# A change to a kernel

A Trainium2 kernel in raw Bass. Each change is traced through the code before it is run; then its result is given, and at the end why.

## The inputs

From the reference program:

~~~python
kernel_name = 'mk_xattn_ffn_d1_seqx_r8_18c863'
~~~

The reference program's inputs, by name, type and shape:

~~~text
x: float32 [8, 128, 512]
ctx_4096: float32 [8, 128, 512]
mask_1x1xSxS2_bk0: bool [1, 1, 128, 128]
L0_xattn_Wq: float32 [512, 4096]
L0_xattn_Wk: float32 [512, 1024]
L0_xattn_Wv: float32 [512, 1024]
L0_xattn_Wo: float32 [4096, 512]
L0_ffn_w1: float32 [1376, 512]
L0_ffn_w2: float32 [1376, 512]
L0_ffn_w3: float32 [512, 1376]
~~~

## The kernel

This version passes the check below. Parts that the changes do not touch are left out, as marked.

~~~python
import numpy as np
import concourse.bass as bass
import concourse.mybir as mybir
B, S, D = 8, 128, 512
TOK = B * S
KT = D // 128
NKV, G, DH = 8, 4, 128
NQ = NKV * G
HID = 1376
# ... lines 10 to 15 stand in the diff
EPS = 1e-5
# ... lines 17 to 20 left out
def nf4_constants():
    code = np.array(NF4_CODE, np.float32)
    bounds = (code[:-1] + code[1:]) * np.float32(0.5)
    steps = []
    for i in range(15):
        d = np.float32(code[i + 1] - code[i])
        for c in (d, np.nextafter(d, np.float32(9)), np.nextafter(d, np.float32(-9))):
            if np.float32(code[i] + c) == code[i + 1]:
                steps.append(float(c))
# ... lines 30 to 36 stand in the diff
    BOUNDS, STEPS = nf4_constants()
    ctx = ExitStack()
    with ctx:
        def sem(name):
            return ctx.enter_context(nc.semaphore(name))
        def sb(name, shape, dt=f32, where=ctx):
            return where.enter_context(nc.sbuf_tensor(name, shape, dt))
        y = sb("y", [128, B, D])
        tab = sb("tab", [128, 3, 128])
        mt8 = sb("mt8", [128, S], u8)
        maskf = sb("maskf", [128, S])
        nomask = sb("nomask", [128, S])
        keep = sb("keep", [128, S])
        csq = sb("csq", [128, 2, S])
# ... lines 51 to 59 left out
        nfv = sb("nfv", [128, CH])
        nfa = sb("nfa", [128, CH])
# ... lines 62 to 64 left out
        nfr = sb("nfr", [128, CH // BLK])
        stage = sb("stage", [128, 4, 512])
        nrm = sb("nrm", [128, 2, D])
# ... lines 68 to 72 left out
        xh = sb("xh", [128, KT, TOK], f32r)
        xl = sb("xl", [128, KT, TOK], f32r)
        with ExitStack() as ffn:
            hh = sb("hh", [128, HT, TOK], f32r, ffn)
            hl = sb("hl", [128, HT, TOK], f32r, ffn)
            with ExitStack() as down:
                w3l = sb("w3l", [128, HT, D], f32r, down)
            sg = sb("sg", [128, 2, 512], f32, ffn)
            hf = sb("hf", [128, 2, 512], f32, ffn)
# ... lines 82 to 87 left out
        qT = sb("qT", [128, 2, G, 512])
# ... lines 89 to 95 left out
        wch, wcl = [wch0, wch1], [wcl0, wcl1]
# ... lines 97 to 101 left out
        with ExitStack() as context:
            cth = sb("cth", [128, KT, TOK], f32r, context)
            ctl = sb("ctl", [128, KT, TOK], f32r, context)
        with ExitStack() as loop:
# ... lines 106 to 111 stand in the diff
        wol1 = sb("wol1", [128, G, D], f32r)
        woh, wol = [woh0, woh1], [wol0, wol1]
        ks_d = nc.dram_tensor("ks_scratch", (NKV, 2, 128, 512), f32, kind="Internal").ap()
        vs_d = nc.dram_tensor("vs_scratch", (NKV, 2, 128, B // 2, DH), f32, kind="Internal").ap()
        dq12 = nc.dram_tensor("dq12_scratch", (128, 2 * NFW), f32, kind="Internal").ap()
        dq3 = nc.dram_tensor("dq3_scratch", (128, NFW), f32, kind="Internal").ap()
        bank = [ctx.enter_context(nc.psum_tensor(f"bank{i}", [128, 512], f32)) for i in range(5)]
        avp = ctx.enter_context(nc.psum_tensor("avp", [128, 2, 512], f32))
        trp = ctx.enter_context(nc.psum_tensor("trp", [128, 512], f32))
        prj, prj2, lgp = [bank[0], bank[1]], [bank[2], bank[3]], bank[4]
        trg = [trp, lgp]
        tab_in, mask_in, x_in = sem("tab_in"), sem("mask_in"), sem("x_in")
        piece_in = [sem(f"piece_in{i}") for i in range(4)]
        early_in = [sem(f"early_in{i}") for i in range(8)]
        piece_hi, piece_lo, piece_lo_dve = sem("piece_hi"), sem("piece_lo"), sem("piece_lo_dve")
        k_out = [sem(f"k_out{i}") for i in range(8)]
# ... lines 128 to 130 left out
        nf_in, nf_max, nf_norm, nf_above = sem("nf_in"), sem("nf_max"), sem("nf_norm"), sem("nf_above")
        nf_acc, nf_scaled, nf_out = sem("nf_acc"), sem("nf_scaled"), sem("nf_out")
        consts, masks, mask_count = sem("consts"), sem("masks"), sem("mask_count")
        ln_var, ln_guess, ln_step = sem("ln_var"), sem("ln_guess"), sem("ln_step")
        xn_done, xt_done, xt_hi, xt_lo = sem("xn_done"), sem("xt_done"), sem("xt_hi"), sem("xt_lo")
        proj_done, cs_done, roped = sem("proj_done"), sem("cs_done"), sem("roped")
# ... lines 137 to 142 left out
        out_done, y_done = sem("out_done"), sem("y_done")
        wt_done, wt_hi, wt_lo = sem("wt_done"), sem("wt_hi"), sem("wt_lo")
        gate_done, silu_done, h_done, h_hi, h_lo = (sem("gate_done"), sem("silu_done"), sem("h_done"), sem("h_hi"),
                                                    sem("h_lo"))
        mask_step = sem("mask_step")
        down_done, final_done, stored = sem("down_done"), sem("final_done"), sem("stored")
        block = ctx.enter_context(nc.Block())
        def wait(eng, what, value):
            if not isinstance(value, int) or value > 0:
                eng.wait_ge(what, value)
        NSTEP = NKV * B
        NUNIT = NKV * 2 * G
        AHEAD = 6
        def unit_parts(u):
# ... lines 157 to 207 stand in the diff
        def wt_bank(n):
            return prj[n % 2] if n < 2 else trg[n % 2]
# ... lines 210 to 212 left out
        def _(sp):
            def piece(n, src, slot):
# ... lines 215 to 234 stand in the diff
                part = products(ru, slot)
                sp.dma_start(sw[0:64, slot, :], part[64:128, 1, :]).then_inc(swapped[slot], 16)
                sp.dma_start(sw[64:128, slot, :], part[0:64, 1, :]).then_inc(swapped[slot], 16)
            def query_swap(u):
                if u < NUNIT:
# ... lines 240 to 274 stand in the diff
                    for i in range(8):
                        wait(sp, k_out[i], 32)
# ... lines 277 to 290 left out
            def head_piece(p):
                kv, i = p // 8, p % 8
                if kv < NKV - 1:
                    src = wq_d[(kv + 1) * 4 + i] if i < 4 else wo_d[(kv + 1) * 4 + i - 4]
                    piece(32 + p, src, p % 4)
            def head(kv):
                last = kv == NKV - 1
                j = 8 * kv
                head_piece(j + 3)
# ... lines 300 to 311 stand in the diff
                head_piece(j + 5)
# ... lines 313 to 322 left out
                if not last:
                    wait(sp, logits_done, j + 8)
                    sp.dma_start(kcur[:, 1, :], ks_d[kv + 1, 1]).then_inc(k_in[1], 16)
                head_piece(j + 9)
                query_swap(j + AHEAD + 6)
# ... lines 328 to 338 stand in the diff
                wait(sp, wt_done, n - 3)
                col = (n % 2) * NFW + (n // 2) * D
                sp.dma_start(stage[:, n % 4, :], dq12[:, col:col + D]).then_inc(piece_in[n % 4], 16)
            sp.dma_start(kcur[:, 1, :], ks_d[0, 1]).then_inc(k_in[1], 16)
# ... lines 343 to 365 stand in the diff
            for b in range(B):
                wait(sp, final_done, b + 1)
                sp.dma_start(out_d[b], y[:, b, :]).then_inc(stored, 16)
            wait(sp, stored, 16 * B)
        @block.tensor
        def _(pe):
            def three(out, pairs):
                n = len(pairs)
                for i, (wh, wl, mh, ml) in enumerate(pairs):
                    nc.tensor.matmul(out, wh, mh, start=i == 0, stop=False)
                    nc.tensor.matmul(out, wh, ml, start=False, stop=False)
                    last = nc.tensor.matmul(out, wl, mh, start=False, stop=i == n - 1)
                return last
            def transpose4(out, src, p=128):
                for i in range(4):
                    last = nc.tensor.transpose(out[0:p, i * 128:(i + 1) * 128], src(i), tab[:, 2, :])
                return last
# ... lines 383 to 393 left out
            def out_unit(j):
# ... lines 395 to 400 left out
                wh, wl = woh[kv % 2], wol[kv % 2]
                for g in range(G):
                    ah, al = ath[:, slot, g * 128:(g + 1) * 128], atl[:, slot, g * 128:(g + 1) * 128]
                    nc.tensor.matmul(o, ah, wh[:, g, :], start=g == 0, stop=False)
# ... lines 405 to 435 stand in the diff
                    split(pe, 20 + 4 * c)
                wait(pe, v_copied, v - 1)
# ... lines 438 to 443 stand in the diff
                    q_unit(u)
# ... lines 445 to 545 left out
            def down(b, n, o):
# ... lines 547 to 550 left out
                return nc.tensor.matmul(o, al, w3h[0:p, n, :], start=False, stop=n == HT - 1)
            outs = [prj[0], prj[1], prj2[0], prj2[1]]
            w3_transposes(0)
# ... lines 554 to 561 stand in the diff
                        last.then_inc(down_done, 1)
                if n < HT - 2:
# ... lines 564 to 570 left out
        def _(act):
            def nf_above_bound(c, i):
                if i == 0:
                    act.wait_ge(nf_norm, c + 1)
                n = 15 * c + i
                wait(act, nf_acc, n - 1)
                nc.scalar.activation(nfp[:, n % 2, :], nf_bufs(c)[0][:, :], ACT.Sign, bias=bnd[:, i:i + 1])\
                    .then_inc(nf_above, 1)
            def high(n):
# ... lines 580 to 584 left out
                else:
                    kv = (n - 32) // 8
                    if n % 8 < 4:
                        hi = flat(wqh[:, slot, :, :])
                        act.wait_ge(proj_done, NK + 8 * kv + 5 + slot)
                    else:
                        hi = woh[(kv + 1) % 2][:, slot, :]
                        act.wait_ge(*((out_done, 8 * kv) if kv > 0 else (vproj_done, 16)))
# ... lines 593 to 617 stand in the diff
                act.wait_ge(logits_done, j + 1)
# ... lines 619 to 622 left out
            def head(kv):
                last = kv == NKV - 1
                for b in range(B):
# ... lines 626 to 632 stand in the diff
                        weights(j + 2)
                    act.wait_ge(at_done, j + 1)
# ... lines 635 to 641 stand in the diff
                        token_hi(0)
# ... lines 643 to 652 left out
            def token_hi(b):
                act.wait_ge(xt_done, B + b + 1)
                nc.scalar.activation(xh[:, :, b * 128:(b + 1) * 128],
                                     xt_bank(b).rearrange("p (k t) -> p k t", k=KT), ACT.Copy).then_inc(xt_hi, 1)
            def silu(n):
# ... lines 658 to 663 stand in the diff
                head(kv)
# ... lines 665 to 668 left out
            for n in range(len(UNITS)):
                t, half = UNITS[n]
# ... lines 671 to 676 left out
                if n > 3 and half == 0 and t < HT - 1:
# ... lines 678 to 686 stand in the diff
                act.wait_ge(wt_done, m + 1)
                if n == 0:
                    act.wait_ge(gate_done, 2 * HT)
# ... lines 690 to 693 left out
        def _(dve):
            def as_f32(ap):
                return ap.bitcast(f32)
            def blocks(ap):
                return ap.rearrange("p (b e) -> p b e", e=BLK)
            def spread(ap):
                return ap.rearrange("p (b o) -> p b o", o=1).to_broadcast([128, CH // BLK, BLK])
            def nf_prepare(c):
                dve.wait_ge(nf_in, 16 * c + 16)
                wait(dve, nf_scaled, c - 1)
                wait(dve, nf_norm, c)
                top = nfm[:, c % 2, :]
                nc.vector.tensor_reduce(top, blocks(nf_bufs(c)[0][:, :]), axis=AX.X, op=ALU.max,
                                        apply_absolute_value=True).then_inc(nf_max, 1)
                dve.wait_ge(nf_max, 3 * c + 1)
                nc.vector.scalar_tensor_tensor(nfg[:, :], top, 0.0, top, ALU.is_equal, ALU.add).then_inc(nf_max, 1)
                dve.wait_ge(nf_max, 3 * c + 2)
                nc.vector.reciprocal(nfr[:, :], nfg[:, :]).then_inc(nf_max, 1)
            def nf_add(c, i):
# ... lines 713 to 722 stand in the diff
                    op = nc.vector.scalar_tensor_tensor(acc[:, :], nfp[:, n % 2, :], STEPS[i], acc[:, :],
                                                        ALU.mult, ALU.add)
                op.then_inc(nf_acc, 1)
# ... lines 726 to 733 left out
            nc.vector.memset(ones[:, :], 1.0).then_inc(consts, 1)
            nc.vector.memset(vcur[:, :, :], 1.0).then_inc(consts, 1)
            for i in range(15):
# ... lines 737 to 766 stand in the diff
                last.then_inc(ln_step, 1)
# ... lines 768 to 788 left out
            def normalise(b, to):
                nc.vector.tensor_scalar(to[:, b % 2, :], y[:, b, :], mv[:, b, 0:1], rstd[:, b:b + 1],
                                        ALU.subtract, ALU.mult).then_inc(xn_done, 1)
            def token_lo(b, round, src):
                dve.wait_ge(xt_hi, 8 * round + b + 1)
# ... lines 794 to 844 stand in the diff
                    .then_inc(y_done, 1)
            def head(kv):
                last = kv == NKV - 1
                for b in range(B):
# ... lines 849 to 855 left out
                    nc.vector.tensor_tensor(
# ... lines 857 to 859 left out
                        ALU.mult).then_inc(an_done, 1)
# ... lines 861 to 876 stand in the diff
                    if last and b == 4:
                        dve.wait_ge(y_done, NSTEP - 5)
                        dve.wait_ge(roped, NK + NUNIT)
# ... lines 880 to 910 left out
            dve.wait_ge(y_done, NSTEP)
            ln_stats(4, range(6, B))
            for b in range(4, 6):
# ... lines 914 to 926 stand in the diff
                    token_lo(6, 1, xt_bank(6))
                    token_lo(7, 1, xt_bank(7))
# ... lines 929 to 931 left out
                if n > 3 and half == 0 and t < HT - 1:
# ... lines 933 to 947 stand in the diff
                                        ALU.subtract).then_inc(wt_lo, 1)
            outs = [prj[0], prj[1], prj2[0], prj2[1]]
# ... lines 950 to 953 left out
        def _(pool):
# ... lines 955 to 963 left out
            def first_low(n):
                pool.wait_ge(piece_hi, n + 1)
                hi, lo = parts(n)
                nc.gpsimd.tensor_tensor(lo, source(n)[0], hi.bitcast(f32), ALU.subtract).then_inc(piece_lo, 1)
# ... lines 968 to 971 left out
            def nf_blocks(buf, by):
                blocks = buf[:, :].rearrange("p (b e) -> p b e", e=BLK)
                return nc.gpsimd.tensor_tensor(blocks, blocks, by.rearrange("p (b o) -> p b o", o=1)
                                               .to_broadcast([128, CH // BLK, BLK]), ALU.mult)
            def nf_normalise(c):
                pool.wait_ge(nf_max, 3 * c + 3)
                nf_blocks(nf_bufs(c)[0], nfr[:, :]).then_inc(nf_norm, 1)
# ... lines 979 to 1000 stand in the diff
                if u < 8:
                    pool.wait_ge(k_out[u], 32)
# ... lines 1003 to 1005 left out
            for u in range(AHEAD):
                query_rope(u)
# ... lines 1008 to 1013 stand in the diff
                nc.gpsimd.tensor_tensor(part, part,
                                        maskf[:, :].rearrange("p (o t) -> p o t", o=1).to_broadcast([128, G, S]),
                                        ALU.mult).then_inc(weights_done, 1)
            def head(kv):
                last = kv == NKV - 1
# ... lines 1019 to 1037 stand in the diff
                        power(2, range(2, 4))
            mask(0)
            mask(1)
# ... lines 1041 to 1057 stand in the diff
    from concourse.bass_utils import run_bass_kernel_spmd
# ... lines 1059 to 1075 stand in the diff
    sign = np.where(np.arange(DH) < DH // 2, 1.0, -1.0)[:, None]
# ... lines 1077 to 1083 stand in the diff
    build(nc, *args, out)
    r = run_bass_kernel_spmd(nc, [arrays], core_ids=[0])
    return r.results[0]["out"]
~~~

## The check

Each version is built for the chip and then run in the instruction-level simulator with its race detector on. The run must end, and the outputs must be finite and agree with the reference within bounds. A version can fail by a data race, a semaphore race, a deadlock, NaN or inf, wrong values, a read of memory that it has not written, or a refusal by the build. The simulator fills memory that was never written with NaN and refuses most reads of bytes that still belong to an earlier tile.

## Change 1, to the kernel above

~~~diff
--- before.py
+++ after.py
@@ -10,6 +10,7 @@
 HT = -(-HID // 128)
 HLAST = HID - 128 * (HT - 1)
 BLK = 64
+W3_RUNS = [[(0, 5), (21, 27)], [(5, 11), (27, 32)], [(11, 16), (32, 38)], [(16, 21), (38, 43)]]
 NFW = 11 * D
 CH = 22 * BLK
 MULT, CAP = 0.08838834764831845, 30.0
@@ -30,7 +31,7 @@
                 break
     assert len(steps) == 15
     return [float(b) for b in bounds], steps
-def build(nc, x_d, ctx_t, wk_d, wv_d, wq_d, wo_d, nf_first, nf_rest, mask_t, table_d, out_d):
+def build(nc, x_d, ctx_t, wk_d, wv_d, wq_d, wo_d, nf_d, mask_t, table_d, out_d):
     from contextlib import ExitStack
     f32, f32r, u8 = mybir.dt.float32, mybir.dt.float32r, mybir.dt.uint8
     ALU, ACT, AX = mybir.AluOpType, mybir.ActivationFunctionType, mybir.AxisListType
@@ -106,6 +107,8 @@
             cs_loop = sb("cs_loop", [128, 2, 2, 512], f32, loop)
             nfx = sb("nfx", [128, CH], f32, loop)
         sb("ffn_place", [128, 6144])
+        with ExitStack() as ffn:
+            nfy = sb("nfy", [128, CH], f32, ffn)
         woh1 = sb("woh1", [128, G, D], f32r)
         with ExitStack() as start:
             cs_start = sb("cs_start", [128, 2, 2, 512], f32, start)
@@ -157,51 +160,51 @@
             return u // 8, u % 8 // 4, u % 4
         NK = 16
         WQ0, WO0 = 24, 28
+        FIRST_POOL = (0, 3, 6, 8, 10, 12, 14, 16, 18, 20, 22, 24, 26)
         NF_BUF = [nfa, nfv, nfx]
         def nf_bufs(c):
-            if c < 2:
+            if c == 0:
                 return nfv, nfa
-            if c > NKV + 1:
-                return nfa, nfv
-            return NF_BUF[2 * c % 3], NF_BUF[(2 * c + 1) % 3]
+            if c > NKV:
+                return [(nfa, nfy), (nfv, nfa), (nfy, nfv)][c - NKV - 1]
+            return NF_BUF[(2 * c - 4) % 3], NF_BUF[(2 * c - 3) % 3]
+        def nf_stored(c):
+            return 32 + 16 * c if c <= NKV else 32 * (c - NKV) + 32 + 16 * NKV
         def products(ru, slot):
             return (cs_start if ru < NK + AHEAD else cs_loop)[:, slot, :, :]
         def split(eng, n):
-            if isinstance(n, int) and n <= WO0:
-                wait(eng, piece_lo, (n + 1) // 2)
-                wait(eng, piece_lo_dve, n // 2)
+            if n <= WO0:
+                early_pool = len([m for m in range(n) if m in FIRST_POOL])
+                wait(eng, piece_lo, early_pool)
+                wait(eng, piece_lo_dve, n - early_pool)
             else:
-                eng.wait_ge(piece_lo, n - WO0 // 2)
+                eng.wait_ge(piece_lo, n - WO0 + len(FIRST_POOL))
         def source(n):
             if 4 <= n < 12:
                 return early[:, n - 4, :], early_in[n - 4], 16
             return stage[:, n % 4, :], piece_in[n % 4], 16 * (1 if n < 4 else n // 4 - 1)
         def parts(n):
-            k, c = n % 4, n // 4
-            if c in (0, 2):
-                return cth[:, k, c * 256:c * 256 + 512], ctl[:, k, c * 256:c * 256 + 512]
-            if c < 6:
-                i = {1: 0, 3: 1, 4: 0, 5: 1}[c]
-                return wch[i][:, k, :], wcl[i][:, k, :]
+            if 1 <= n <= 4 or 12 <= n < 16:
+                k, half = (n - 1, 0) if n <= 4 else (n - 12, 1)
+                return cth[:, k, half * 512:half * 512 + 512], ctl[:, k, half * 512:half * 512 + 512]
+            if n < 12:
+                kv = max(0, n - 4)
+                return wch[kv // 4][:, kv % 4, :], wcl[kv // 4][:, kv % 4, :]
+            k = n % 4
+            if n < WQ0:
+                return wch[n // 4 - 4][:, k, :], wcl[n // 4 - 4][:, k, :]
             return wqh[:, k, :, :].rearrange("p k n -> p (k n)"), wql[:, k, :, :].rearrange("p k n -> p (k n)")
         STAGED = 20
         UNITS = [(0, 0), (1, 0), (0, 1), (1, 1)] + [(t, half) for t in range(2, HT) for half in range(2)]
         def units_of(t):
             return UNITS.index((t, 1)) + 1
-        def nf_keys(u):
-            return range(9 * (u - 5) // 11, 9 * (u - 4) // 11) if u >= 5 else range(0)
         def nf_values(v):
-            if v < 4:
-                return 0, range(9 + 6 * v // 4, 9 + 6 * (v + 1) // 4)
-            return 1, range(15 * (v - 7) // 9, 15 * (v - 6) // 9) if v >= 7 else range(0)
+            return range(15 * v // 13, 15 * (v + 1) // 13) if v < 13 else range(0)
         def first_query(v):
             return {8: 0, 10: 1, 12: 2, 13: 3, 14: 4, 15: 5}.get(v)
         def nf_ffn(n):
-            chunk, m = (10, n - 2) if n < 10 else (11, n - 11)
-            return chunk, range(15 * m // 8, 15 * (m + 1) // 8) if 0 <= m < 8 else []
+            return [divmod(k, 15) for k in range(45 * (n - 2) // 21, 45 * (n - 1) // 21)] if n >= 2 else []
         def nf_head(kv, b):
-            if kv == 0:
-                return {0: [], 7: [12, 13, 14]}.get(b, [2 * b - 2, 2 * b - 1])
             if kv == NKV - 1:
                 return [[0, 1], [2, 3], [4, 5, 6], [7, 8], [9, 10], [11], [12], [13, 14]][b]
             return [[0, 1], [2, 3], [4, 5], [6, 7], [8, 9], [10, 11], [12], [13, 14]][b]
@@ -215,20 +218,34 @@
                 split(sp, n - 3)
                 sp.dma_start(stage[:, slot, :], src).then_inc(piece_in[slot], 16)
             def first_piece(n):
-                table, back = [(ctx_t, 0), (wk_d, 4), (ctx_t, 4), (wk_d, 8), (wv_d, 16), (wv_d, 16), (wq_d, WQ0)][n // 4]
                 if n >= 12:
                     split(sp, n - 3 if n >= 16 else n - 11)
+                if n >= 16:
+                    src = wv_d[n - 16] if n < WQ0 else wq_d[n - WQ0]
+                elif 1 <= n <= 4 or n >= 12:
+                    src = ctx_t[n - 1 if n <= 4 else n - 8]
+                else:
+                    src = wk_d[max(0, n - 4)]
                 dst, arrived, _ = source(n)
-                sp.dma_start(dst, table[n - back]).then_inc(arrived, 16)
-            def nf_load(src, c):
-                if 2 < c <= NKV + 1:
-                    sp.wait_ge(nf_out, 16 * (c - 1))
-                else:
-                    wait(sp, nf_above, 15 * c)
-                sp.dma_start(nf_bufs(c)[0][:, :], src).then_inc(nf_in, 16)
-            def nf_store(dst, c):
+                sp.dma_start(dst, src).then_inc(arrived, 16)
+            def nf_load(c):
+                if c == 1 or c == NKV + 1:
+                    sp.wait_ge(nf_above, 15 * c)
+                elif c > 1:
+                    sp.wait_ge(nf_out, nf_stored(c - 2))
+                sp.dma_start(nf_bufs(c)[0][:, :], nf_d[:, c * CH:(c + 1) * CH]).then_inc(nf_in, 16)
+            def nf_store(c):
                 sp.wait_ge(nf_scaled, c + 1)
-                sp.dma_start(dst, nf_bufs(c)[1][:, :]).then_inc(nf_out, 16)
+                acc = nf_bufs(c)[1]
+                if 1 <= c <= NKV:
+                    sp.dma_start(dq12[:, (c - 1) * CH:c * CH], acc[:, :]).then_inc(nf_out, 16)
+                    return
+                at = 0
+                for lo, hi in W3_RUNS[max(0, c - NKV)]:
+                    sp.dma_start(dq3[:, 0:4 * HID].rearrange("p (a e) -> p a e", a=2)[:, :, lo * BLK:hi * BLK],
+                                 acc[:, :].rearrange("p (a e) -> p a e", a=2)[:, :, at * BLK:(at + hi - lo) * BLK])\
+                        .then_inc(nf_out, 16)
+                    at += hi - lo
             def swap(ru, slot):
                 sp.wait_ge(cs_done, ru + 1)
                 wait(sp, roped, ru - 1)
@@ -240,35 +257,30 @@
                     swap(NK + u, u % 2)
             def k_store(u):
                 wait(sp, roped, u + 1)
-                c, half, kvl = u // 8, u % 8 // 4, u % 4
-                sp.dma_start(ks_d[4 * c + kvl, half], qT[:, u % 8 // 4, u % 4, :]).then_inc(k_out[u % 8], 16)
-            for n in range(12):
+                sp.dma_start(ks_d[u % 8, u // 8], qT[:, u % 8 // 4, u % 4, :]).then_inc(k_out[u % 8], 16)
+            for n in range(5):
                 first_piece(n)
+            sp.dma_start(tab[:, :, :], table_d).then_inc(tab_in, 16)
             sp.dma_start(mt8[:, :], mask_t).then_inc(mask_in, 16)
-            sp.dma_start(tab[:, :, :], table_d).then_inc(tab_in, 16)
-            for n in range(12, 16):
+            for n in range(5, 16):
                 first_piece(n)
             sp.dma_start(y[:, :, :], x_d.rearrange("b s d -> s b d")).then_inc(x_in, 16)
-            nf_load(nf_first[:, 0:CH], 0)
-            swap(0, 0)
-            swap(1, 1)
-            for n in range(16, 20):
-                first_piece(n)
-            k_store(0)
-            for u in range(2, NK):
+            nf_load(0)
+            for u in range(NK):
                 swap(u, u % 2)
-                k_store(u - 1)
-                if u in (9, 12):
-                    for n in (20, 21) if u == 9 else (22, 23):
-                        first_piece(n)
+                if u > 0:
+                    k_store(u - 1)
+                for n in {6: (16, 17), 7: (18, 19), 14: (20,), 15: (21, 22)}.get(u, ()):
+                    first_piece(n)
             k_store(NK - 1)
-            for n in range(24, 28):
+            for n in range(23, 28):
                 first_piece(n)
             for v in range(16):
-                if v == 4:
-                    nf_load(nf_first[:, CH:2 * CH], 1)
+                if v == 13:
+                    nf_load(1)
+                if v == 14:
+                    nf_store(0)
                 if v == 5:
-                    nf_store(dq3[:, 0:CH], 0)
                     for n in range(28, 32):
                         piece(n, wo_d[n - WO0], n % 4)
                 if v == 8:
@@ -300,12 +312,13 @@
                 if kv > 0:
                     wait(sp, av_done, j)
                     sp.dma_start(vcur[:, 4:8, 0:DH], vs_d[kv, 1]).then_inc(v_in[1], 16)
-                nf_store(dq3[:, CH:2 * CH] if kv == 0 else dq12[:, (kv - 1) * CH:kv * CH], kv + 1)
+                if kv > 0:
+                    nf_store(kv)
                 query_swap(j + AHEAD)
                 head_piece(j + 4)
                 query_swap(j + AHEAD + 1)
                 if not last:
-                    nf_load(nf_rest[:, kv * CH:(kv + 1) * CH], kv + 3)
+                    nf_load(kv + 2)
                 if not last:
                     wait(sp, logits_done, j + 4)
                     sp.dma_start(kcur[:, 0, :], ks_d[kv + 1, 0]).then_inc(k_in[0], 16)
@@ -328,11 +341,10 @@
                 head_piece(j + 10)
                 query_swap(j + AHEAD + 7)
                 if last:
-                    wait(sp, nf_out, 16 * 9)
+                    sp.wait_ge(nf_out, nf_stored(NKV - 1))
                     for n in range(4):
                         weights_in(n)
-                if last:
-                    nf_load(nf_first[:, 3 * CH:4 * CH], kv + 3)
+                    nf_load(NKV + 1)
             def weights_in(n):
                 if n < 4:
                     split(sp, 8 * NKV + 24)
@@ -343,23 +355,25 @@
             sp.dma_start(vcur[:, 4:8, 0:DH], vs_d[0, 1]).then_inc(v_in[1], 16)
             for p in range(3):
                 head_piece(p)
-            nf_load(nf_first[:, 2 * CH:3 * CH], 2)
             for kv in range(NKV):
                 head(kv)
-            nf_store(dq12[:, (NKV - 1) * CH:NKV * CH], NKV + 1)
-            wait(sp, nf_out, 16 * 10)
+            nf_store(NKV)
+            sp.wait_ge(nf_out, nf_stored(NKV))
+            nf_load(NKV + 2)
             for n in range(4, 2 * HT):
-                if n == 14:
-                    nf_load(nf_first[:, 4 * CH:5 * CH], 11)
-                if n == 16:
-                    nf_store(dq3[:, 2 * CH:3 * CH], 10)
+                if n == 15:
+                    nf_store(NKV + 1)
+                if n == 17:
+                    nf_load(NKV + 3)
                 weights_in(n)
-            nf_store(dq3[:, 3 * CH:4 * CH], 11)
-            wait(sp, nf_out, 16 * 12)
             w3v = dq3[:, 0:4 * HID].rearrange("p (i h) -> p i h", i=4)
             for n in range(HT):
                 m = 2 * HT + n
                 cols = 128 if n < HT - 1 else HLAST
+                if n in (2, 7):
+                    nf_store(NKV + 2 + n // 7)
+                if n in (2, 5, 8):
+                    sp.wait_ge(nf_out, nf_stored(NKV + 1 + n // 3))
                 wait(sp, wt_done, m - 3)
                 sp.dma_start(stage[:, m % 4, :].rearrange("p (i h) -> p i h", i=4)[:, :, 0:cols],
                              w3v[:, :, n * 128:n * 128 + cols]).then_inc(piece_in[m % 4], 16)
@@ -405,31 +419,35 @@
                     nc.tensor.matmul(o, ah, wl[:, g, :], start=False, stop=False)
                     last = nc.tensor.matmul(o, al, wh[:, g, :], start=False, stop=g == G - 1)
                 last.then_inc(out_done, 1)
+            def first_transposes(i):
+                pe.wait_ge(xn_done, i + 1)
+                wait(pe, xt_lo, i)
+                if i == 0:
+                    pe.wait_ge(masks, 2)
+                    pe.wait_ge(tab_in, 16)
+                transpose4(trp, lambda k: nrm[:, i % 2, k * 128:(k + 1) * 128]).then_inc(xt_done, 1)
             for u in range(NK):
-                c, half, kvl = u // 8, u % 8 // 4, u % 4
-                if u == 0:
-                    split(pe, 8)
-                if u == 4:
-                    split(pe, 12)
-                if u == 8:
-                    split(pe, 16)
+                half, kv = u // 8, u % 8
+                if u > 0:
+                    split(pe, 5 + u if half == 0 else 16)
                 wait(pe, cs_done, u - 1)
                 cs = slice(half * 512, (half + 1) * 512)
-                three(prj[u % 2][:, :], [(wch[c][:, k, kvl * 128:(kvl + 1) * 128], wcl[c][:, k, kvl * 128:(kvl + 1) * 128],
-                                          cth[:, k, cs], ctl[:, k, cs]) for k in range(KT)]).then_inc(proj_done, 1)
-                if u == 0:
+                wh, wl, o = wch[kv // 4][:, kv % 4, :], wcl[kv // 4][:, kv % 4, :], prj[u % 2][:, :]
+                for k in range(KT):
+                    if u == 0:
+                        split(pe, k + 2)
+                    ks = slice(k * 128, (k + 1) * 128)
+                    nc.tensor.matmul(o, wh[:, ks], cth[:, k, cs], start=k == 0, stop=False)
+                    nc.tensor.matmul(o, wh[:, ks], ctl[:, k, cs], start=False, stop=False)
+                    last = nc.tensor.matmul(o, wl[:, ks], cth[:, k, cs], start=False, stop=k == KT - 1)
+                last.then_inc(proj_done, 1)
+                if u == 7:
                     pe.wait_ge(masks, 1)
                     pe.wait_ge(consts, 1)
                     nc.tensor.matmul(trp[:, 0:S], ones[:, :], maskf[:, :], start=True, stop=True)\
                         .then_inc(mask_count, 1)
-                if 6 <= u < 14:
-                    i = u - 6
-                    pe.wait_ge(xn_done, i + 1)
-                    wait(pe, xt_lo, i)
-                    if i == 0:
-                        pe.wait_ge(masks, 2)
-                        pe.wait_ge(tab_in, 16)
-                    transpose4(trp, lambda k: nrm[:, i % 2, k * 128:(k + 1) * 128]).then_inc(xt_done, 1)
+                if u >= 10:
+                    first_transposes(u - 10)
             for v in range(16):
                 c, b = v // B, v % B
                 if v % B == 0:
@@ -438,6 +456,8 @@
                 bs = slice(b * 128, (b + 1) * 128)
                 three(prj2[v % 2][:, :], [(cth[:, k, bs], ctl[:, k, bs], wch[c][:, k, :], wcl[c][:, k, :])
                                           for k in range(KT)]).then_inc(vproj_done, 1)
+                if v < 2:
+                    first_transposes(6 + v)
                 u = first_query(v)
                 if u is not None:
                     pe.wait_ge(xt_lo, 8)
@@ -554,8 +574,7 @@
             w3_transposes(1)
             for n in range(HT):
                 pe.wait_ge(wt_lo, 2 * HT + n + 1)
-                if n == 0:
-                    pe.wait_ge(h_lo, 2 * HT)
+                pe.wait_ge(h_lo, units_of(n))
                 for b in range(4):
                     last = down(b, n, outs[b][:, :])
                     if n == HT - 1:
@@ -593,25 +612,33 @@
                 nc.scalar.activation(hi, stage[:, slot, :], ACT.Copy).then_inc(piece_hi, 1)
             def flat(ap):
                 return ap.rearrange("p k n -> p (k n)")
-            for u in range(NK):
-                if 6 <= u < 14:
-                    i = u - 6
-                    act.wait_ge(xt_done, i + 1)
-                    nc.scalar.activation(xh[:, :, i * 128:(i + 1) * 128],
-                                         trp[:, :].rearrange("p (k t) -> p k t", k=KT), ACT.Copy).then_inc(xt_hi, 1)
-                if u == 0:
-                    act.wait_ge(consts, 3)
-                for i in nf_keys(u):
-                    nf_above_bound(0, i)
+            def first_hi(n):
+                src, arrived, value = source(n)
+                if 16 <= n < WQ0:
+                    act.wait_ge(proj_done, 12 if n < 20 else 16)
+                act.wait_ge(arrived, value)
+                nc.scalar.activation(parts(n)[0], src, ACT.Copy).then_inc(piece_hi, 1)
+            def first_token_hi(i):
+                act.wait_ge(xt_done, i + 1)
+                nc.scalar.activation(xh[:, :, i * 128:(i + 1) * 128],
+                                     trp[:, :].rearrange("p (k t) -> p k t", k=KT), ACT.Copy).then_inc(xt_hi, 1)
+            for n in range(16):
+                first_hi(n)
+            for u in range(10, NK):
+                first_token_hi(u - 10)
+                if u >= 12:
+                    first_hi(u + 4)
+            act.wait_ge(consts, 3)
             for v in range(16):
                 act.wait_ge(vproj_done, v + 1)
                 wait(act, v_out[v % 4], 16 * (v // 4))
                 nc.scalar.activation(vst[:, v % 4, :], prj2[v % 2][:, :], ACT.Copy).then_inc(v_copied, 1)
-                chunk, bounds = nf_values(v)
-                for i in bounds[0:1]:
-                    nf_above_bound(chunk, i)
-                for i in bounds[1:]:
-                    nf_above_bound(chunk, i)
+                if v < 2:
+                    first_token_hi(6 + v)
+                for n in range(20 + 2 * v, 22 + 2 * v) if v < 4 else ():
+                    first_hi(n)
+                for i in nf_values(v):
+                    nf_above_bound(0, i)
                 if 9 <= v < 13:
                     high(28 + v - 9)
             def weights(j):
@@ -626,7 +653,7 @@
                     j = 8 * kv + b
                     bounds = nf_head(kv, b)
                     for i in bounds[0:1]:
-                        nf_above_bound(kv + 2, i)
+                        nf_above_bound(kv + 1, i)
                     if not last:
                         high(32 + j)
                     if j + 2 < NSTEP:
@@ -635,7 +662,7 @@
                     wait(act, out_done, j - 3)
                     nc.scalar.activation(ath[:, j % 4, :], trp[:, :], ACT.Copy).then_inc(at_hi, 1)
                     for i in bounds[1:]:
-                        nf_above_bound(kv + 2, i)
+                        nf_above_bound(kv + 1, i)
                     if last and b == 5:
                         weight_hi(0)
                         weight_hi(1)
@@ -658,6 +685,10 @@
                 act.wait_ge(gate_done, n + 1)
                 wait(act, h_done, n - 1)
                 nc.scalar.activation(sg[:, n % 2, :], prj[n % 2][:, :], ACT.Silu).then_inc(silu_done, 1)
+            def hidden_hi(n):
+                t, half = UNITS[n]
+                act.wait_ge(h_done, n + 1)
+                nc.scalar.activation(hh[:, t, half * 512:(half + 1) * 512], hf[:, n % 2, :], ACT.Copy).then_inc(h_hi, 1)
             weights(0)
             weights(1)
             for kv in range(NKV):
@@ -678,9 +709,13 @@
                     weight_hi(2 * t + 2)
                     weight_hi(2 * t + 3)
                 silu(n)
-                chunk, bounds = nf_ffn(n)
-                for i in bounds:
-                    nf_above_bound(chunk, i)
+                if n > 0:
+                    hidden_hi(n - 1)
+                for c, i in nf_ffn(n):
+                    nf_above_bound(NKV + 1 + c, i)
+            hidden_hi(2 * HT - 1)
+            for c, i in nf_ffn(2 * HT):
+                nf_above_bound(NKV + 1 + c, i)
             for n in range(HT):
                 m = 2 * HT + n
                 p = 128 if n < HT - 1 else HLAST
@@ -713,10 +748,10 @@
                 n, acc = 15 * c + i, nf_bufs(c)[1]
                 dve.wait_ge(nf_above, n + 1)
                 if i == 0:
-                    if c == 1 or c > NKV + 1:
-                        dve.wait_ge(nf_out, 16 * c)
-                    if c == 2:
+                    if c == 1:
                         dve.wait_ge(vproj_done, 16)
+                    if c == NKV + 1:
+                        dve.wait_ge(out_done, NSTEP)
                     op = nc.vector.tensor_scalar(acc[:, :], nfp[:, n % 2, :], STEPS[0], NF4_CODE[0], ALU.mult, ALU.add)
                 else:
                     dve.wait_ge(nf_acc, n)
@@ -737,30 +772,22 @@
                 last = nc.vector.memset(bnd[:, i:i + 1], -BOUNDS[i])
             last.then_inc(consts, 1)
             nc.vector.memset(half_neg[:, :], -0.5).then_inc(consts, 1)
-            def first_piece(n):
-                src, arrived, value = source(n)
+            def first_low(n):
+                dve.wait_ge(piece_hi, n + 1)
                 hi, lo = parts(n)
-                if n == 16:
-                    dve.wait_ge(proj_done, 8)
-                if n == 20:
-                    dve.wait_ge(proj_done, 16)
-                dve.wait_ge(arrived, value)
-                nc.vector.tensor_copy(hi, src).then_inc(piece_hi, 1)
-                if n % 2:
-                    dve.wait_ge(piece_hi, n + 1)
-                    nc.vector.tensor_tensor(lo, src, as_f32(hi), ALU.subtract).then_inc(piece_lo_dve, 1)
-            for n in range(12):
-                first_piece(n)
+                nc.vector.tensor_tensor(lo, source(n)[0], as_f32(hi), ALU.subtract).then_inc(piece_lo_dve, 1)
+            for n in (1, 2, 4):
+                first_low(n)
             dve.wait_ge(mask_in, 16)
             nc.vector.tensor_copy(maskf[:, :], mt8[:, :]).then_inc(masks, 1)
-            dve.wait_ge(mask_count, 1)
-            dve.wait_ge(tab_in, 16)
-            nc.vector.tensor_scalar(nomask[:, :], trp[:, 0:S], 0.5, None, ALU.is_lt).then_inc(mask_step, 1)
-            nc.vector.tensor_scalar(keep[:, :], trp[:, 0:S], 0.5, None, ALU.is_gt).then_inc(mask_step, 1)
-            dve.wait_ge(mask_step, 2)
-            nc.vector.tensor_tensor(maskf[:, :], maskf[:, :], nomask[:, :], ALU.add)
-            nc.vector.tensor_tensor(csq[:, 0, :], tab[:, 0, :], keep[:, :], ALU.mult)
-            nc.vector.tensor_tensor(csq[:, 1, :], tab[:, 1, :], keep[:, :], ALU.mult).then_inc(masks, 1)
+            def mask_tables():
+                dve.wait_ge(mask_count, 1)
+                nc.vector.tensor_scalar(nomask[:, :], trp[:, 0:S], 0.5, None, ALU.is_lt).then_inc(mask_step, 1)
+                nc.vector.tensor_scalar(keep[:, :], trp[:, 0:S], 0.5, None, ALU.is_gt).then_inc(mask_step, 1)
+                dve.wait_ge(mask_step, 2)
+                nc.vector.tensor_tensor(maskf[:, :], maskf[:, :], nomask[:, :], ALU.add)
+                nc.vector.tensor_tensor(csq[:, 0, :], tab[:, 0, :], keep[:, :], ALU.mult)
+                nc.vector.tensor_tensor(csq[:, 1, :], tab[:, 1, :], keep[:, :], ALU.mult).then_inc(masks, 1)
             def ln_moments(k, tokens, ahead=0):
                 for b in tokens[ahead:]:
                     last = nc.vector.bn_stats(stat[:, b, :], y[:, b, :])
@@ -794,51 +821,44 @@
                 ts = slice(b * 128, (b + 1) * 128)
                 nc.vector.tensor_tensor(xl[:, :, ts], src.rearrange("p (k t) -> p k t", k=KT),
                                         as_f32(xh[:, :, ts]), ALU.subtract).then_inc(xt_lo, 1)
+            def token(i):
+                token_lo(i, 0, trp[:, :])
+                if i + 2 < B:
+                    dve.wait_ge(xt_done, i + 1)
+                    normalise(i + 2, nrm)
+            dve.wait_ge(tab_in, 16)
             for u in range(NK):
                 rope_parts(u, u % 2, tab[:, 0:2, :])
-                if u < 2:
-                    first_piece(12 + 2 * u)
-                    first_piece(13 + 2 * u)
-                if u == 1:
+                if u < 6:
+                    first_low(5 + 2 * u)
+                if u == 5:
                     dve.wait_ge(x_in, 16)
                     for b in range(4):
                         nc.vector.bn_stats(stat[:, b, :], y[:, b, :])
-                if u == 2:
+                if u == 6:
                     ln_moments(0, range(B), 4)
-                if u == 3:
+                if u == 7:
                     ln_rstd(0, range(B))
                     normalise(0, nrm)
                     normalise(1, nrm)
-                if 6 <= u < 14:
-                    i = u - 6
-                    token_lo(i, 0, trp[:, :])
-                    if i + 2 < B:
-                        dve.wait_ge(xt_done, i + 1)
-                        normalise(i + 2, nrm)
-                if 8 <= u < 12:
-                    first_piece(u + 8)
-                if u == 4:
-                    nf_prepare(0)
-                    dve.wait_ge(nf_max, 3)
-                    nc.vector.tensor_tensor(blocks(nfv[:, :]), blocks(nfv[:, :]), spread(nfr[:, :]), ALU.mult)\
-                        .then_inc(nf_norm, 1)
-                for i in nf_keys(u):
+                if u == 8:
+                    mask_tables()
+                if u >= 10:
+                    token(u - 10)
+                if u in (13, 14):
+                    first_low(2 * u - 9)
+            nf_prepare(0)
+            for v in range(16):
+                if v < 2:
+                    token(6 + v)
+                if 1 <= v < 5:
+                    first_low(19 + 2 * v)
+                for i in nf_values(v):
                     nf_add(0, i)
-            for n in range(20, 24):
-                first_piece(n)
-            for v in range(16):
-                if v < 4:
-                    first_piece(24 + v)
-                if v == 6:
-                    nf_prepare(1)
-                chunk, bounds = nf_values(v)
-                for i in bounds[0:1]:
-                    nf_add(chunk, i)
                 u = first_query(v)
                 if u is not None:
                     rope_parts(NK + u, u % 2, csq[:, :, :])
-                for i in bounds[1:]:
-                    nf_add(chunk, i)
+            nf_prepare(1)
             def add_out(unit):
                 dve.wait_ge(out_done, unit + 1)
                 nc.vector.tensor_tensor(y[:, unit % 8, :], prj2[unit % 2][:, :], y[:, unit % 8, :], ALU.add)\
@@ -861,16 +881,14 @@
                     bounds = nf_head(kv, b)
                     before = max(1, len(bounds) - 1)
                     for i in bounds[:before]:
-                        nf_add(kv + 2, i)
-                    if kv == 0 and b == 0:
-                        nf_prepare(2)
+                        nf_add(kv + 1, i)
                     if b == 6 and not last:
-                        nf_prepare(kv + 3)
+                        nf_prepare(kv + 2)
                     u = j + AHEAD
                     if u < NUNIT:
                         rope_parts(NK + u, u % 2, csq[:, :, :])
                     for i in bounds[before:]:
-                        nf_add(kv + 2, i)
+                        nf_add(kv + 1, i)
                     dve.wait_ge(at_hi, j + 1)
                     nc.vector.tensor_tensor(atl[:, j % 4, :], trp[:, :], as_f32(ath[:, j % 4, :]),
                                             ALU.subtract).then_inc(at_lo, 1)
@@ -914,13 +932,10 @@
                 token_lo(b, 1, xt_bank(b))
                 normalise(b + 2, sw)
             def hidden(n):
-                t, half = UNITS[n]
                 dve.wait_ge(silu_done, n + 1)
                 wait(dve, h_lo, n - 1)
                 nc.vector.tensor_tensor(hf[:, n % 2, :], prj2[n % 2][:, :], sg[:, n % 2, :], ALU.mult)\
                     .then_inc(h_done, 1)
-                dve.wait_ge(h_done, n + 1)
-                nc.vector.tensor_copy(hh[:, t, half * 512:(half + 1) * 512], hf[:, n % 2, :]).then_inc(h_hi, 1)
             for n in range(len(UNITS)):
                 t, half = UNITS[n]
                 if n == 1:
@@ -933,15 +948,18 @@
                     weight_lo(2 * t + 2)
                     weight_lo(2 * t + 3)
                 hidden(n)
-                if n in (1, 10):
-                    nf_prepare(10 + n // 10)
-                chunk, bounds = nf_ffn(n)
-                for i in bounds:
-                    nf_add(chunk, i)
+                if n in (1, 7, 14):
+                    nf_prepare(NKV + 1 + n // 7)
+                for c, i in nf_ffn(n):
+                    nf_add(NKV + 1 + c, i)
+            for c, i in nf_ffn(2 * HT):
+                nf_add(NKV + 1 + c, i)
             for n in range(HT):
                 m = 2 * HT + n
                 p = 128 if n < HT - 1 else HLAST
                 dve.wait_ge(wt_hi, m + 1)
+                if n == 2:
+                    dve.wait_ge(h_lo, 2 * HT)
                 nc.vector.tensor_tensor(w3l[0:p, n, :].rearrange("h (a r q) -> h a q r", a=2, q=2),
                                         trg[m % 2][0:p, :].rearrange("h (a q r) -> h a q r", a=2, q=2),
                                         as_f32(w3h[0:p, n, :]).rearrange("h (a r q) -> h a q r", a=2, q=2),
@@ -979,22 +997,20 @@
             def nf_rescale(c):
                 pool.wait_ge(nf_acc, 15 * c + 15)
                 nf_blocks(nf_bufs(c)[1], nfm[:, c % 2, :]).then_inc(nf_scaled, 1)
-            for n in range(0, 12, 2):
+            for n in (0, 3, 6):
                 first_low(n)
             for u in range(NK):
                 if u >= 8:
                     pool.wait_ge(k_out[u - 8], 16)
                 rope(u, u % 2, qT[:, u % 8 // 4, u % 4, :])
-                if u < 2:
-                    first_low(12 + 2 * u)
-                if u == 2:
+                for n in {0: (8,), 2: (10,), 3: (12,), 5: (14,), 12: (16,), 13: (18,)}.get(u, ()):
+                    first_low(n)
+                if u == 5:
                     power(0, range(B))
-                if u in (8, 10):
-                    first_low(u + 8)
-            for n in range(20, 28, 2):
+            first_low(20)
+            nf_normalise(0)
+            for n in (22, 24, 26):
                 first_low(n)
-            nf_rescale(0)
-            nf_normalise(1)
             pool.wait_ge(masks, 2)
             def query_rope(u):
                 kv, half, g = unit_parts(u)
@@ -1008,6 +1024,9 @@
                 if u in (1, 3):
                     for n in (28 + u - 1, 29 + u - 1):
                         low(n % 4, woh0[:, n % 4, :], wol0[:, n % 4, :], n)
+                if u == 3:
+                    nf_rescale(0)
+            nf_normalise(1)
             def mask(j):
                 pool.wait_ge(exp_done, j + 1)
                 part = eb[:, j % 2, :].rearrange("p (g t) -> p g t", g=G)
@@ -1019,19 +1038,17 @@
                 for b in range(B):
                     j, slot = 8 * kv + b, b % 4
                     if b == 7 and not last:
-                        nf_normalise(kv + 3)
-                    if b == 0:
-                        nf_rescale(kv + 1)
-                        if kv == 0:
-                            nf_normalise(2)
+                        nf_normalise(kv + 2)
+                    if b == 0 and kv > 0:
+                        nf_rescale(kv)
                     if not last and b < 4:
                         low(slot, flat(wqh[:, slot, :, :]), flat(wql[:, slot, :, :]), 32 + j)
                     elif not last:
                         low(slot, woh[(kv + 1) % 2][:, slot, :], wol[(kv + 1) % 2][:, slot, :], 32 + j)
+                    if j + 2 < NSTEP:
+                        mask(j + 2)
                     if j + AHEAD < NUNIT:
                         query_rope(j + AHEAD)
-                    if j + 2 < NSTEP:
-                        mask(j + 2)
                     if last and b == 4:
                         power(1, range(0, 2))
                     if last and b == 5:
@@ -1041,17 +1058,18 @@
             for kv in range(NKV):
                 head(kv)
             power(3, range(4, 6))
-            nf_rescale(NKV + 1)
+            nf_rescale(NKV)
             power(4, range(6, B))
             for n, (t, half) in enumerate(UNITS):
                 cs = slice(half * 512, (half + 1) * 512)
                 pool.wait_ge(h_hi, n + 1)
                 nc.gpsimd.tensor_tensor(hl[:, t, cs], hf[:, n % 2, :], hh[:, t, cs].bitcast(f32), ALU.subtract)\
                     .then_inc(h_lo, 1)
-                if n in (1, 10):
-                    nf_normalise(10 + n // 10)
-                if n in (9, 18):
-                    nf_rescale(10 + n // 18)
+                if n in (1, 7, 14):
+                    nf_normalise(NKV + 1 + n // 7)
+                if n in (9, 16):
+                    nf_rescale(NKV + 1 + n // 16)
+            nf_rescale(NKV + 3)
 def kernel(x, ctx_4096, mask_1x1xSxS2_bk0, L0_xattn_Wq, L0_xattn_Wk, L0_xattn_Wv, L0_xattn_Wo,
            L0_ffn_w1, L0_ffn_w2, L0_ffn_w3):
     import concourse.bacc as bacc
@@ -1059,17 +1077,17 @@
     f = np.ascontiguousarray
     x, ctx_ = np.asarray(x), np.asarray(ctx_4096)
     ct = ctx_.reshape(TOK, D).T.reshape(KT, 128, 2, 512).transpose(2, 0, 1, 3).reshape(8, 128, 512)
-    wk = np.asarray(L0_xattn_Wk).reshape(KT, 128, 2, 512).transpose(2, 0, 1, 3).reshape(8, 128, 512)
+    wk = np.asarray(L0_xattn_Wk).reshape(KT, 128, NKV, 128).transpose(2, 1, 0, 3).reshape(8, 128, 512)
     wv = np.asarray(L0_xattn_Wv).reshape(KT, 128, 2, 512).transpose(2, 0, 1, 3).reshape(8, 128, 512)
     wq = np.asarray(L0_xattn_Wq).reshape(KT, 128, NQ, 128).transpose(2, 1, 0, 3).reshape(NQ, 128, 512)
     wo = np.asarray(L0_xattn_Wo).reshape(NQ, 128, D)
     w1, w2, w3 = (np.asarray(w) for w in (L0_ffn_w1, L0_ffn_w2, L0_ffn_w3))
     parts = [np.pad(w, ((0, HT * 128 - HID), (0, 0))).reshape(HT, 128, D).transpose(1, 0, 2).reshape(128, NFW)
              for w in (w1, w2)]
-    parts.append(np.pad(w3.reshape(2, 128, 2 * HID).transpose(1, 0, 2).reshape(128, 4 * HID),
-                        ((0, 0), (0, NFW - 4 * HID))))
-    nf = np.split(np.concatenate(parts, axis=1), 12, axis=1)
-    nf_first, nf_rest = (np.concatenate([nf[c] for c in cs], axis=1) for cs in ([8, 9, 0, 10, 11], range(1, 8)))
+    by_row = np.pad(w3.reshape(2, 128, 43, BLK).transpose(1, 0, 2, 3), ((0, 0), (0, 0), (0, 1), (0, 0)))
+    cols = [[b for lo, hi in runs for b in range(lo, hi)] for runs in W3_RUNS]
+    third = [by_row[:, :, (c + [43])[:11]].reshape(128, CH) for c in cols]
+    nf = np.concatenate([third[0]] + parts + third[1:], axis=1)
     mask = f(np.asarray(mask_1x1xSxS2_bk0)[0, 0].T)
     inv = (np.float32(1.0) / np.float32(10000.0) ** (np.arange(0, DH, 2, dtype=np.float32) / np.float32(DH))).astype(np.float32)
     phase = np.tile(np.arange(S, dtype=np.float32)[None, :] * inv[:, None], (2, 1)).astype(np.float32)
@@ -1077,7 +1095,7 @@
     table = np.stack([np.cos(phase), sign * np.sin(phase), np.eye(128)], axis=1).astype(np.float32)
     nc = bacc.Bacc("TRN2", target_bir_lowering=False, num_devices=1)
     arrays = {"x_in": f(x), "ctx_pieces": f(ct), "wk_pieces": f(wk), "wv_pieces": f(wv), "wq_pieces": f(wq),
-              "wo_pieces": f(wo), "nf_first": f(nf_first), "nf_rest": f(nf_rest), "mask_t": mask, "tables": table}
+              "wo_pieces": f(wo), "nf_chunks": f(nf), "mask_t": mask, "tables": table}
     args = [nc.dram_tensor(name, a.shape, mybir.dt.from_np(a.dtype), kind="ExternalInput").ap()
             for name, a in arrays.items()]
     out = nc.dram_tensor("out", (B, S, D), mybir.dt.float32, kind="ExternalOutput").ap()
~~~

### Trace

1. Hunks in order.
- `W3_RUNS`, one `nf_d` input, and `nfy` [128, 1408] f32 allocated after `ffn_place`, scope closed before `woh1`.
- New `nf_bufs`, `nf_stored`, `FIRST_POOL`, `split`, `parts`, `nf_values`, `nf_ffn`, `nf_head`.
- SP: first pieces reordered, `nf_load`/`nf_store` rewritten, `k_store` by key head, w3 read by runs.
- PE: key loop by head, `first_transposes`, `h_lo` wait per tile.
- ACT: `first_hi`, `first_token_hi`, `hidden_hi`.
- DVE: `first_low`, `mask_tables`, `token`, new NF4 schedule, waits before `nfy` and `w3l`.
- Pool: low parts by `FIRST_POOL`, rescale/normalise moved, `mask` before `query_rope`.
- Host: `wk`, w3 and `nf` layout.

2. Do the first pieces agree? Piece 0 is wk head 0, 1-4 are context k=0..3, 5-11 are heads 1..7, 12-15 the second half. SP takes `ctx_t[n - 8]` = 4..7 there, and `parts` gives the matching places. The host's `wk` is (head, p, k, d), so `wh[:, ks]` picks k. `k_store` writes `ks_d[u % 8, u // 8]`, which is head and half.

3. Does `split` count true? Pool takes 0,3,6,8,10,12,14,16,18,20,22,24,26 and DVE 1,2,4, then 5+2u for u<6, then 17,19 and 21,23,25,27. Each list ascends, 13 + 15 = 28. PE at u=0 asks k+2 (context k is piece k+1), at u=1 asks 6 (piece 5, made by DVE after rope 0), and at u=8 asks 16. `first_hi` overwrites `wch[0]` after `proj_done` 12, whose last reader is u=11, and `wch[1]` after 16.

4. Can the start deadlock? SP at u=6 loads 16 and 17 and needs pieces 12 and 13 low: Pool u=3, DVE u=4, both behind swaps already issued. At u=15, piece 22 needs piece 18, which is Pool u=13. Piece 27 needs piece 23: DVE v=2, with its high part on ACT v=1. ACT at v=0 waits `nf_norm` 1, and Pool reaches it after `first_low(20)`, whose high part ACT made earlier in that trip. No cycle in the printed lines. Where SP swaps the first queries in the v loop is left out, as is the placement of `early`.

5. Bank `trp`: the mask count is at u=7, DVE reads it in `mask_tables`, and transposes start at u=10 after `masks` 2. Each next transpose waits `xt_lo` i. `normalise(i + 2)` waits `xt_done` i+1 before reusing the `nrm` slot. This closes.

6. NF4 buffers. With NKV = 8 the chunks are 0, 1..8, 9..11. Chunk 0 is nfv->nfa, 1 nfv->nfx, 2 nfa->nfv, 3 nfx->nfa, and 8 nfa->nfv. Chunk 9 is nfa->nfy, 10 nfv->nfa, 11 nfy->nfv. An accumulator that is the previous input is first written after `nf_above` passes that chunk. `nfx` over context waits `vproj_done` 16. `nfy` lies over `woh1`, and its first write waits `out_done` NSTEP, after the last unit's matmuls. Load 11 into `nfy` waits the store of chunk 9.

7. `nf_stored`: chunk 0 gives 32, chunk 8 gives 160, then 192, 224, 256. Two DMAs make each w3 store. At w3 n=2 the store of chunk 10 goes out before the wait for 192, but SP had already seen 192 in `nf_load(11)`. Store 11 at n=7 follows the wait for 224 at n=5. `nf_out` closes.

8. Do the runs cover w3? Tile n needs blocks 2n, 2n+1 and 21+2n..23+2n. n=1 needs 2,3 and 23..25, in run 0. n=2 needs 5 and 27, run 1, waited there. n=5 needs 11 and 32, run 2, waited there. n=8 needs 16 and 38, run 3, waited there. The padding block is zero and `is_equal` makes its divisor 1.

9. Does each `nf_in` wait name its own load? `nf_prepare(c)` waits `16 * c + 16`, so a later load must not be in flight together with load c. Load 2: before it SP performs `query_swap(j + AHEAD)`, which needs `cs_done` from the DVE trip after `nf_prepare(1)`, so load 1 was seen. Loads 3..8: load kv+2 follows store kv, which needs `nf_rescale(kv)`. Pool issues that after `nf_normalise(kv + 1)`, which waits on `nf_max` of `nf_prepare(kv + 1)`. Ordered. Load 9 follows store 7 and chunk 8's `nf_above`, so load 8 was seen.

10. Load 10 against load 9. In the last head SP does `nf_load(NKV + 1)`, gated only on `nf_above` 135. Then come `nf_store(NKV)`, `sp.wait_ge(nf_out, nf_stored(NKV))` and `nf_load(NKV + 2)`. The store waits `nf_scaled` 9. That is `nf_rescale(NKV)`, which Pool issues after the heads and before any FFN unit. Its own wait is on `nf_acc` of chunk 8 only. Load 9 is first observed by DVE in `nf_prepare(9)` at FFN unit 1, and by Pool's `nf_normalise(9)` at unit 1, both later than that rescale. Nothing from load 9's completion reaches the issue of load 10.

11. Consequence: both DMAs add 16 to `nf_in`, and the DVE wait for 160 may be met by part of load 9 plus part of load 10. Does the SP queue order them? The Trainium skill's DMA page says completion is not FIFO per issuing engine, and that two DMAs in flight on one semaphore can satisfy the earlier wait before the data has landed. The store waited between them is a different DMA on `nf_out`; it may have finished before load 9 on some engine. The old code gated its load 11 on `nf_above` 165, after load 10 was consumed, so this overlap is new. If the wait passes early, the `nfa` read races too.

12. Load 11 waits store 9, which needs rescale 9; Pool reaches that at unit 9, after normalise 10 at unit 7, so loads 9 and 10 were seen by then.

13. FFN tail. `hidden_hi(n-1)` on ACT follows `silu(n)`. `hf` reuse waits `h_lo` n-1, and Pool's low part waits `h_hi`. `nf_ffn` puts chunk 9 on n=2..8, 10 on 9..15, 11 on 16..22; prepares at 1, 7, 14 precede them. SP at weight 15 waits rescale 9 (Pool unit 9), which needs weights only through 13. PE's down projection writes `prj` after `wt_lo` 23, which DVE reaches after all `hidden`; `h_lo` `units_of(n)` covers tile n. Assuming `w3l` and `sg` start together, as the scopes suggest, `w3l` tiles 0 and 1 cover `sg`, last read by DVE in `hidden(21)`, whose `h_done` 22 ACT waits for in `hidden_hi(21)` before the copy that raises `wt_hi` to 23, and DVE waits for that; tiles 2 and 3 cover `hf`, guarded by `h_lo` 22. This closes.

14. Pool's `mask(j + 2)` now precedes `query_rope(j + AHEAD)`. At j=8kv+2, step j+2 needs unit j+5, roped one trip earlier. This closes.

15. Weighing: data layout, buffers and `nf_out` hold. One fault stands out: loads 9 and 10 share `nf_in` with no order between load 9's completion and load 10's issue. A detector working on ordering should report the `nf_in` wait first. The remaining doubt is that the store's completion lies between them in time, so a detector that follows only the actual order might stay silent. The forecast is a semaphore race on `nf_in`.

Verdict before the run: it fails with a semaphore race (chance of passing: 36 in 100).

### Result

The version passed the check. It also gave the right result on a Trainium2 chip.

## Why change 1 passed

A near version failed with a data race:

~~~text
RaceCondition: Single-core race (core 0)
WRITE(w3l) without proper synchronization with prior op READ(hf) which is Pool instruction #271, but this WRITE is only synchronized with Pool instructions through #270.
Prior Instruction I-8979 :  PL TensorTensor wait:S[h_hi]>=21 out=[dt.float32r@hl_set+10240:[[11264, 128], [1, 512]]] in=[dt.float32@hf_set:[[1024, 128], [1, 512]], dt.float32@hh_set+10240:[[11264, 128], [1, 512]]] op=AluOpType.subtract  update:S[h_lo]++1
[cut]
~~~

From that version to this one:

~~~diff
--- before.py
+++ after.py
@@ -959,4 +959,6 @@
                 p = 128 if n < HT - 1 else HLAST
                 dve.wait_ge(wt_hi, m + 1)
+                if n == 2:
+                    dve.wait_ge(h_lo, 2 * HT)
                 nc.vector.tensor_tensor(w3l[0:p, n, :].rearrange("h (a r q) -> h a q r", a=2, q=2),
                                         trg[m % 2][0:p, :].rearrange("h (a q r) -> h a q r", a=2, q=2),
~~~

The easiest place to break is `w3l`, allocated in a scope that closes before `sg` and `hf`. It appears to start where `sg` starts, so its tile 2 lies on slot 0 of `hf`; the message confirms an overlap.

The near version lacks only `if n == 2:` and `dve.wait_ge(h_lo, 2 * HT)`. Its message names the DVE write of `w3l` against Pool's read of `hf` with `h_hi` >= 21, which is unit 20, (10, 0). The last such wait DVE made was in `hidden(21)`, `wait(dve, h_lo, n - 1)`, so 20: units 0 to 19 only. With HT = 11 the added wait asks 22, so both last Pool reads are done, and through `h_hi` ACT's reads too.

Before the change, PE waited `pe.wait_ge(h_lo, 2 * HT)` at n = 0. Transposes for tile 2 likely follow that wait (body left out), so `wt_done` and `wt_hi` carried the order to DVE. The change asks only `units_of(n)`, 3 at n = 0, and the carried order is lost.

Rule, from the message: a write needs synchronisation with the prior read on another engine. The chip run was right; the near version on a chip is not run.

The trace in hindsight. Step 11 went wrong: the store "may have finished before load 9 on some engine". Step 10's "Nothing from load 9's completion reaches the issue of load 10" falls with it, and so does the fault named in step 15, which repeats it. SP issues load 9, then store 8, then waits `sp.wait_ge(nf_out, nf_stored(NKV))`, 160, which needs all of store 8.

Both move 128 partitions, so by the Trainium skill's DMA page k is 16 and both use all 16 engines. The page also says a semaphore increment is a strongly ordered write, landing after every earlier write from that SDMA engine. Store 8's increments therefore follow load 9's data and its own increments. The page's non-FIFO example is a later k = 1 DMA, and its shared-semaphore warning concerns DMAs in flight together; neither fits here. That the checker models this is likely, not shown.

The step quoted the consequence without counting k or applying the ordered write. Step 13 correctly closed `hf` with `h_lo` 22, but did not rank it as the main risk.

To carry over. When a change loosens one engine's wait, find which reused buffers were protected through it on other engines. Before calling two same-queue DMAs on one semaphore unordered, check whether a fully waited DMA issued between them covers all their SDMA engines.
